# A change to a kernel

A Trainium2 kernel in raw Bass. Each change is traced through the code before it is run; then its result is given, and at the end why.

## The inputs

From the reference program:

~~~python
kernel_name = 'mk_perceiver_d4_seqx_r4_002b12'
~~~

The reference program's inputs, by name, type and shape:

~~~text
x: float32 [8, 64, 256]
ctx_1024: float32 [8, 1601, 256]
fside_SxS2_0: float32 [64, 1601]
mask_Bx1xSxS2_bk0: bool [8, 1, 64, 1601]
mask_BxS2_bk0: bool [8, 1601]
L0_xattn_W_pts: float32 [256, 16]
L0_xattn_b_pts: float32 [16]
L0_xattn_W_w: float32 [256, 16]
L0_xattn_b_w: float32 [16]
L0_xattn_W_k: float32 [256, 256]
L0_xattn_b_k: float32 [256]
L0_xattn_W_v: float32 [256, 256]
L0_xattn_b_v: float32 [256]
L0_xattn_W_o: float32 [256, 256]
L0_xattn_b_o: float32 [256]
L0_attn_w_qkv: float32 [768, 256]
L0_attn_b_qkv: float32 [768]
L0_attn_w_out: float32 [256, 256]
L0_attn_b_out: float32 [256]
L0_ffn_Wr: float32 [256, 8]
L0_ffn_br: float32 [8]
L0_ffn_W_up: float32 [4, 256, 682]
L0_ffn_b_up: float32 [4, 682]
L0_ffn_W_down: float32 [8, 682, 256]
L0_ffn_b_down: float32 [8, 256]
L1_xattn_W_q: float32 [256, 256]
L1_xattn_W_k: float32 [256, 256]
L1_xattn_W_v: float32 [256, 256]
L1_xattn_W_proj: float32 [256, 256]
L1_xattn_b_proj: float32 [256]
L1_attn_ln0_g: float32 [256]
L1_attn_ln0_b: float32 [256]
L1_attn_pre_g: float32 [256]
L1_attn_pre_b: float32 [256]
L1_attn_post_g: float32 [256]
L1_attn_post_b: float32 [256]
L1_attn_tm_decay: float32 [1024]
L1_attn_tm_first: float32 [1024]
L1_attn_tm_mix_k: float32 [256]
L1_attn_tm_mix_v: float32 [256]
L1_attn_tm_mix_r: float32 [256]
L1_attn_tm_Wk: float32 [256, 1024]
L1_attn_tm_Wv: float32 [256, 1024]
L1_attn_tm_Wr: float32 [256, 1024]
L1_attn_tm_Wo: float32 [1024, 256]
L1_attn_cm_mix_k: float32 [256]
L1_attn_cm_mix_r: float32 [256]
L1_attn_cm_Wk: float32 [256, 1024]
L1_attn_cm_Wv: float32 [1024, 256]
L1_attn_cm_Wr: float32 [256, 256]
L1_ffn_w_freq_real: float32 [256, 256]
L1_ffn_w_freq_imag: float32 [256, 256]
L1_ffn_bias: float32 [256]
L2_xattn_g1: float32 [256]
L2_xattn_b1: float32 [256]
L2_xattn_g2: float32 [256]
L2_xattn_b2: float32 [256]
L2_xattn_Wq: float32 [256, 1024]
L2_xattn_Wkv: float32 [256, 2048]
L2_xattn_Wout: float32 [1024, 256]
L2_attn_rkv_w: float32 [1536, 256]
L2_attn_out_w: float32 [256, 512]
L2_attn_time_decay: float32 [256]
L2_attn_time_first: float32 [256]
L2_attn_time_decay_rev: float32 [256]
L2_attn_time_first_rev: float32 [256]
L2_ffn_router_w: float32 [8, 256]
L2_ffn_expert_gate: float32 [8, 256, 512]
L2_ffn_expert_up: float32 [8, 256, 512]
L2_ffn_expert_down: float32 [8, 512, 256]
L2_ffn_shared_gate: float32 [256, 512]
L2_ffn_shared_up: float32 [256, 512]
L2_ffn_shared_down: float32 [512, 256]
L3_xattn_Wq: float32 [256, 256]
L3_xattn_bq: float32 [256]
L3_xattn_Wk: float32 [256, 256]
L3_xattn_Wv: float32 [256, 256]
L3_xattn_Wo: float32 [256, 256]
L3_xattn_bo: float32 [256]
L3_xattn_scale_mul_log: float32 [1, 16, 1, 1]
L3_attn_Wq: float32 [256, 1024]
L3_attn_Wk: float32 [256, 256]
L3_attn_Wv: float32 [256, 256]
L3_attn_Wo: float32 [1024, 256]
L3_ffn_gate_w: float32 [32, 256]
L3_ffn_gate_bias: float32 [32]
L3_ffn_w_gate: float32 [32, 128, 256]
L3_ffn_w_up: float32 [32, 128, 256]
L3_ffn_w_down: float32 [32, 256, 128]
L3_ffn_sh_gate: float32 [256, 256]
L3_ffn_sh_up: float32 [256, 256]
L3_ffn_sh_down: float32 [256, 256]
~~~

## The kernel

This version passes the check below. Parts that the changes do not touch are left out, as marked.

~~~python
from contextlib import ExitStack
import concourse.bass as bass
from concourse import mybir
F32 = mybir.dt.float32
F16 = mybir.dt.float16
I32 = mybir.dt.int32
U32 = mybir.dt.uint32
U8 = mybir.dt.uint8
BF16 = mybir.dt.bfloat16
ALU = mybir.AluOpType
ACT = mybir.ActivationFunctionType
AX = mybir.AxisListType
P = 128
B, S, D = 8, 64, 256
# ... lines 15 to 51 left out
        self.X = self.sb(ctx, "X", [P, NT, D])
# ... lines 53 to 59 left out
        self.dve_link = Link(self.sem("dve_link"))
        self.act_link = Link(self.sem("act_link"))
        self.pool_link = Link(self.sem("pool_link"))
# ... lines 63 to 79 left out
def rsqrt(nc, link, out, v, tmp):
    link(nc.vector.tensor_scalar(tmp.bitcast(I32), v.bitcast(I32), 1, None, ALU.logical_shift_right))
    link(nc.vector.tensor_scalar(out.bitcast(I32), tmp.bitcast(I32), -1, RSQRT_SEED, ALU.mult, ALU.add))
    for _ in range(3):
        link(nc.vector.scalar_tensor_tensor(tmp, out, -0.5, out, ALU.mult, ALU.mult))
        link(nc.vector.tensor_tensor(tmp, tmp, v, ALU.mult))
        link(nc.vector.scalar_tensor_tensor(out, tmp, 1.5, out, ALU.add, ALU.mult))
class Norm:
    def __init__(self, k, ctx, name, n=NT):
# ... lines 89 to 93 left out
        self.tmp = k.sb(ctx, name + "_tmp", [P, n])
        self.rstd = k.sb(ctx, name + "_rstd", [P, n])
    def run(self, nc, link, dst, src, part=P, steps=("moments", "inverse", "scaling"), paced=None):
# ... lines 97 to 103 left out
        if "inverse" in steps:
# ... lines 105 to 111 left out
            rsqrt(nc, link, self.rstd[0:part, :], self.var[0:part, :], self.tmp[0:part, :])
# ... lines 113 to 176 left out
def layer_0_xattn(k):
# ... lines 178 to 195 left out
    with ExitStack() as c:
# ... lines 197 to 233 left out
        norm = Norm(k, c, "l0x_norm")
# ... lines 235 to 239 left out
        with nc.Block() as block:
# ... lines 241 to 353 left out
            def _(act):
                act.preload_act_table_set("exp_and_others")
# ... lines 356 to 362 left out
                st.end(nc.scalar.activation(zw[:], zw[:], ACT.Exp), "weights_exp")
# ... lines 364 to 372 left out
                def weigh(t):
                    act.wait_ge(scored, t + 1)
                    nc.scalar.activation(att[:], below[:], ACT.Exp, scale=float(D) ** -0.5).then_inc(att_exp, 1)
# ... lines 376 to 398 left out
            def _(dve):
# ... lines 400 to 442 left out
                def score(n):
# ... lines 444 to 505 left out
                for n in range(NT * PAIRS):
# ... lines 507 to 509 left out
                    score(n)
# ... lines 511 to 530 left out
        self.wl = sb("w_qkv_l", [P, NC, 3 * D], F16)
        self.b = sb("b_qkv", [P, 3 * D])
        self.w_o = sb("w_o", [P, NC, D])
        self.b_o = sb("b_o", [P, D])
        self.loaded, self.rest_loaded = k.sem("l0a_w_loaded"), k.sem("l0a_rest_loaded")
        self.high_made, self.split_made = k.sem("l0a_w_high"), k.sem("l0a_w_split")
    def load(self, sp):
        ins = self.k.ins
        sp.dma_start(self.w[:], chunked(ins["L0_attn_w_qkv_t"])).then_inc(self.loaded, 16)
        sp.dma_start(self.b[:], row(ins["L0_attn_b_qkv"]).to_broadcast([P, 3 * D])).then_inc(self.rest_loaded, 16)
        sp.dma_start(self.w_o[:], chunked(ins["L0_attn_w_out_t"])).then_inc(self.rest_loaded, 16)
        sp.dma_start(self.b_o[:], row(ins["L0_attn_b_out"]).to_broadcast([P, D])).then_inc(self.rest_loaded, 16)
    RESTS = 16 * 3
    def split_high(self, act):
        act.wait_ge(self.loaded, 16)
        self.k.nc.scalar.activation(self.wh[:], self.w[:], ACT.Copy, scale=self.SCALE).then_inc(self.high_made, 1)
    def split_low(self, dve):
        dve.wait_ge(self.high_made, 1)
        self.k.nc.vector.scalar_tensor_tensor(self.wl[:], self.w[:], self.SCALE, self.wh[:], ALU.mult,
                                              ALU.subtract).then_inc(self.split_made, 1)
def layer_0_attn(k):
    nc, PS, w = k.nc, k.PS, k.l0a_weights
    DH = D // H
    R = H // 2
    HB = B // 2
    HT = NT // 2
    ROOM = S
    GAIN = 64.0
    TOP = GAIN * GAIN
    OUT = DH + 2
    HALF_PI = 1.5707963267948966
    SIGN_BIT, HALF_BITS = 0x80000000, 0x3F000000
    sem = lambda n: k.sem("l0a_" + n)
    paced = sem("paced")
    normed, turned, x_high, x_low = sem("normed"), sem("turned"), sem("x_high"), sem("x_low")
    qk_made, qk_biased, squared, scaled = sem("qk_made"), sem("qk_biased"), sem("squared"), sem("scaled")
    qk_high, stacked_high, stacked_low = sem("qk_high"), sem("stacked_high"), sem("stacked_low")
    blank, fill_made, q_filled, k_filled = sem("blank"), sem("fill_made"), sem("q_filled"), sem("k_filled")
    scored, clipped, signed = sem("scored"), sem("clipped"), sem("signed")
    logs, ratio, angle, distance, score = sem("logs"), sem("ratio"), sem("angle"), sem("distance"), sem("score")
    v_made, spread, attended = sem("v_made"), sem("spread"), sem("attended")
    o_ready, o_turned, o_copied, projected, biased = (sem("o_ready"), sem("o_turned"), sem("o_copied"),
                                                      sem("projected"), sem("biased"))
    with ExitStack() as c:
        sb = lambda n, shape, dt=F32: k.sb(c, "l0a_" + n, shape, dt)
        pair = lambda n, shape, dt=F32: [sb(f"{n}{h}", shape, dt) for h in range(2)]
        xn = sb("xn", [P, NT, D])
        xh = sb("xh", [P, NC, TOK], F16)
        xl = sb("xl", [P, NC, TOK], F16)
        qk = pair("qk", [P, 2, HT, D])
        sq = pair("sq", [P, 2, HT, D])
        n2 = sb("n2", [P, 2, 2 * HT * H])
        rn = sb("rn", [P, 2, 2 * HT * H])
        rtmp = sb("rtmp", [P, 2, 2 * HT * H])
        qn = pair("qn", [P, 2, HT, D])
        q16 = pair("q16", [P, 2, HT, D], F16)
        stack = pair("stack", [P, 2, HT, H, ROOM])
        turn = pair("turn", [P, 2, R, HT * P], F16)
        cos = sb("cos", [P, B, R * S])
        a = sb("a", [P, B, R * S])
        g = sb("g", [P, B, R * S])
        nc_inv = sb("nc_inv", [P, B, R])
        v_rows = sb("v_rows", [P, B, R, DH])
        v_out = sb("v_out", [P, B, R, 2, OUT])
        floor = sb("floor", [P, NT, H])
        o = sb("o", [P, NT, H, DH])
        oT = sb("oT", [P, NT, NC, P])
        one = sb("one", [P, 1])
        far = sb("far", [P, 1])
        norm = Norm(k, c, "l0a_norm")
        flat = lambda t: t[:].rearrange("p a t d -> p (a t d)")
        few = lambda t, p0, p1: t[:, 2 * p0:2 * p1, :].rearrange("p b n -> p (b n)")
        mine = lambda t, h: t[:, h * HB:(h + 1) * HB, :].rearrange("p b n -> p (b n)")
        UNITS = ((0, 2), (2, 3), (3, 4))
        FILL_BANK, SCORE_BANK, OUT_BANK = (6, 7, 0, 1), (2, 4, 6, 0), (2, 3, 6, 7)
        SPARE = 5
        V_BANK, TURN_BANK, PROJ_BANK = 4, (0, 1, 2), (4, 5, 3)
        with nc.Block() as block:
            @block.gpsimd
            def _(pool):
                link = k.pool_link.on(pool)
                for h in range(2):
                    link(nc.gpsimd.memset(stack[h][:, :, :, :, 3 * DH:].rearrange("p a t h d -> p (a t h) d"), 0.0))
                link(nc.gpsimd.memset(v_out[:], 0.0))
                for half in range(2):
                    at = slice(half * S, (half + 1) * S)
                    link(nc.gpsimd.memset(v_out[at, :, :, half, OUT - 1].rearrange("p b r -> p (b r)"), 1.0))
                pool.sem_inc(blank, 1)
                pool.wait_ge(normed, 1)
                pool.wait_ge(w.rest_loaded, w.RESTS)
                nc.gpsimd.tensor_tensor(k.X[:], k.X[:], w.b_o[:].unsqueeze(1).to_broadcast([P, NT, D]),
                                        ALU.add).then_inc(biased, 1)
            @block.tensor
            def _(pe):
                k.warm_through_norm(pe, paced, SPARE)
                pe.wait_ge(normed, 1)
                for h in range(2):
                    for j in range(NC):
                        for t in range(HT):
                            last = nc.tensor.transpose(PS[:, 6 + h, (j * HT + t) * P:(j * HT + t + 1) * P],
                                                       xn[:, h * HT + t, j * P:(j + 1) * P], k.ident[:])
                    last.then_inc(turned, 1)
                def project(out, t, at):
                    terms = [(x, m, j) for x, m in ((xh, w.wh), (xh, w.wl), (xl, w.wh)) for j in range(NC)]
                    for i, (x, m, j) in enumerate(terms):
                        last = nc.tensor.matmul(out, x[:, j, t * P:(t + 1) * P], m[:, j, at], start=(i == 0),
                                                stop=(i == len(terms) - 1))
                    return last
                k.warm(SPARE, 4)
                pe.wait_ge(w.split_made, 1)
                for t in range(NT):
                    pe.wait_ge(x_low, t // HT + 1)
                    project(PS[:, t, :], t, slice(0, 2 * D)).then_inc(qk_made, 1)
                def wait_filled(n):
                    if n < 8:
                        pe.wait_ge((q_filled, k_filled)[n % 2], n // 2 + 1)
                    else:
                        pe.wait_ge(q_filled, n - 8 + 5)
                def fill(n):
                    h, f = n // 8, n % 8
                    t, at, side = f // 4, (f // 2 % 2) * 4, f % 2
                    if n >= 4:
                        wait_filled(n - 4)
                    elif n >= 2:
                        pe.wait_ge(qk_biased, n - 1)
                    for i in range(4):
                        last = nc.tensor.transpose(
                            PS[:, FILL_BANK[n % 4], i * P:(i + 1) * P],
                            stack[h][:, side, t, 2 * (at + i):2 * (at + i + 1), :].rearrange("p g d -> p (g d)"),
                            k.ident[:])
                    last.then_inc(fill_made, 1)
                def scores(b):
                    h, at = b // HB, slice(b % HB * S, (b % HB + 1) * S)
                    for r in range(R):
                        for half in range(2):
                            rows = slice(half * S, half * S + 3 * DH)
                            last = nc.tensor.matmul(
                                PS[half * S:(half + 1) * S, SCORE_BANK[b // 2] + b % 2, r * S:(r + 1) * S],
                                turn[h][rows, 1, r, at], turn[h][rows, 0, r, at], start=True, stop=True)
                    return last
                pe.wait_ge(qk_biased, NT)
                k.warm(SPARE, 8)
                pe.wait_ge(squared, 2)
                k.warm(SPARE, 10)
                pe.wait_ge(scaled, 1)
                k.warm(SPARE, 12)
                pe.wait_ge(blank, 1)
                for h in range(2):
                    pe.wait_ge(stacked_high, h + 1)
                    pe.wait_ge(stacked_low, h + 1)
                    if h == 0:
                        for n in range(6):
                            fill(n)
                        pe.wait_ge(qk_biased, NT)
                        pe.wait_ge(q_filled, 2)
                        pe.wait_ge(k_filled, 2)
                        scores(0)
                        fill(6)
                        fill(7)
                        scores(1).then_inc(scored, 1)
                        pe.wait_ge(q_filled, 4)
                        pe.wait_ge(k_filled, 4)
                        scores(2)
                        scores(3).then_inc(scored, 1)
                    else:
                        for n in range(8, 16):
                            fill(n)
                        wait_filled(15)
                        scores(4)
                        scores(5).then_inc(scored, 1)
                        scores(6)
                        scores(7).then_inc(scored, 1)
# ... lines 703 to 706 left out
                pe.wait_ge(distance, 2)
                k.warm(SPARE, 8)
                pe.wait_ge(score, 1)
                k.warm(SPARE, 9)
                for u, (p0, p1) in enumerate(UNITS):
                    pe.wait_ge(spread, u + 1)
                    if u == 1:
                        pe.wait_ge(signed, 2)
                    for b in range(2 * p0, 2 * p1):
                        for r in range(R):
                            last = nc.tensor.matmul(
                                PS[b % 2 * S:(b % 2 + 1) * S, OUT_BANK[b // 2], r * 2 * OUT:(r + 1) * 2 * OUT],
                                a[:, b, r * S:(r + 1) * S], v_out[:, b, r, :, :].rearrange("p g d -> p (g d)"),
                                start=True, stop=True)
                        if b < 2 * p1 - 1:
                            k.warm(SPARE, 1)
                    last.then_inc(attended, 1)
                def turn_out(u):
                    pe.wait_ge(o_ready, u + 1)
                    for t in range(*UNITS[u]):
                        for j in range(NC):
                            src = o[:, t, j * H // 2:(j + 1) * H // 2, :].rearrange("p h d -> p (h d)")
                            last = nc.tensor.transpose(PS[:, TURN_BANK[u], (t % HT * NC + j) * P:(t % HT * NC + j + 1) * P],
                                                       src, k.ident[:])
                    last.then_inc(o_turned, 1)
                def project_out(u):
                    pe.wait_ge(o_copied, u + 1)
                    for t in range(*UNITS[u]):
                        for j in range(NC):
                            last = nc.tensor.matmul(PS[:, PROJ_BANK[u], t % HT * D:(t % HT + 1) * D], oT[:, t, j, :], w.w_o[:, j, :],
                                                    start=(j == 0), stop=(j == NC - 1))
                    last.then_inc(projected, 1)
                pe.wait_ge(w.rest_loaded, w.RESTS)
                k.warm(SPARE, 4)
                turn_out(0)
                turn_out(1)
                project_out(0)
                project_out(1)
                turn_out(2)
                project_out(2)
            @block.scalar
            def _(act):
                link = k.act_link.on(act)
                halves = lambda h: slice(h * HT * P, (h + 1) * HT * P)
                for h in range(2):
                    act.wait_ge(turned, h + 1)
                    nc.scalar.activation(xh[:, :, halves(h)], PS[:, 6 + h, :].rearrange("p (c n) -> p c n", c=NC),
                                         ACT.Copy).then_inc(x_high, 1)
                def square(h):
                    act.wait_ge(qk_biased, (h + 1) * HT)
                    nc.scalar.activation(flat(sq[h]), flat(qk[h]), ACT.Square).then_inc(squared, 1)
                def high(h):
                    act.wait_ge(scaled, h + 1)
                    nc.scalar.activation(flat(q16[h]), flat(qn[h]), ACT.Copy, scale=GAIN).then_inc(qk_high, 1)
                    act.wait_ge(qk_high, h + 1)
                    each = lambda side: q16[h][:, side, :, :].rearrange("p t (h d) -> p (t h) d", d=DH).unsqueeze(
                        2).to_broadcast([P, HT * H, 2, DH])
                    slots = lambda side: stack[h][:, side, :, :, :].rearrange("p t h d -> p (t h) d")
                    nc.scalar.activation(slots(0)[:, :, 0:2 * DH].rearrange("p n (x d) -> p n x d", x=2), each(0), ACT.Copy)
                    nc.scalar.activation(slots(1).rearrange("p n (x y d) -> p n x y d", x=2, y=2)[:, :, :, 0, :], each(1),
                                         ACT.Copy).then_inc(stacked_high, 1)
                def fill(n):
                    h, f = n // 8, n % 8
                    t, at = f // 4, (f // 2 % 2) * 4
                    act.wait_ge(fill_made, n + 1)
                    nc.scalar.activation(turn[h][:, f % 2, at:at + 4, t * P:(t + 1) * P],
                                         PS[:, FILL_BANK[n % 4], :].rearrange("p (r n) -> p r n", r=4),
                                         ACT.Copy).then_inc(q_filled, 1)
                def both_logs(h):
                    act.wait_ge(clipped, h + 1)
                    nc.scalar.activation(mine(g, h), mine(a, h), ACT.Ln, bias=one[:], scale=-1.0 / TOP).then_inc(logs, 1)
                    act.wait_ge(logs, 2 * h + 1)
                    nc.scalar.activation(mine(a, h), mine(a, h), ACT.Ln, bias=one[:], scale=1.0 / TOP).then_inc(logs, 1)
                square(0)
                square(1)
                high(0)
                fill(0)
                fill(2)
                high(1)
                fill(4)
                fill(6)
                for n in range(8, 16):
                    fill(n)
                both_logs(0)
                both_logs(1)
                for h in range(2):
                    act.wait_ge(ratio, h + 1)
                    link(nc.scalar.activation(mine(g, h), mine(g, h), ACT.Exp, scale=0.5))
                for h in range(2):
                    nc.scalar.activation(mine(g, h), mine(g, h), ACT.Arctan).then_inc(angle, 1)
                for h in range(2):
                    act.wait_ge(distance, h + 1)
                    link(nc.scalar.activation(mine(g, h), mine(g, h), ACT.Ln, bias=far[:], scale=4.0))
                for p0, p1 in UNITS:
                    nc.scalar.activation(few(a, p0, p1), few(g, p0, p1), ACT.Exp, scale=-3.2).then_inc(score, 1)
                for u, (t0, t1) in enumerate(UNITS):
                    act.wait_ge(o_turned, u + 1)
                    at = slice(t0 % HT * D, t0 % HT * D + (t1 - t0) * D)
                    nc.scalar.activation(oT[:, t0:t1, :, :].rearrange("p t c n -> p (t c n)"), PS[:, TURN_BANK[u], at],
                                         ACT.Copy).then_inc(o_copied, 1)
            @block.vector
            def _(dve):
                link = k.dve_link.on(dve)
                v = nc.vector
                v.memset(one[:], 1.0)
                v.memset(far[:], 1.0 + HALF_PI)
                norm.run(nc, link, xn, k.X, paced=paced).then_inc(normed, 1)
                for h in range(2):
                    at = slice(h * HT * P, (h + 1) * HT * P)
                    dve.wait_ge(x_high, h + 1)
                    v.tensor_tensor(xl[:, :, at], PS[:, 6 + h, :].rearrange("p (c n) -> p c n", c=NC), xh[:, :, at],
                                    ALU.subtract).then_inc(x_low, 1)
                dve.wait_ge(w.rest_loaded, w.RESTS)
                def bias(t):
                    dve.wait_ge(qk_made, t + 1)
                    halved = lambda x: x.rearrange("p (a d) -> p a d", a=2)
                    v.scalar_tensor_tensor(qk[t // HT][:, :, t % HT, :], halved(PS[:, t, :]), 1.0 / w.SCALE,
                                           halved(w.b[:, 0:2 * D]), ALU.mult, ALU.add).then_inc(qk_biased, 1)
                heads = lambda x: flat(x).rearrange("p (n d) -> p n d", d=DH)
                def sums(h):
                    dve.wait_ge(squared, h + 1)
                    link(v.tensor_reduce(n2[:, h, :], heads(sq[h]), AX.X, ALU.add))
                def inverses():
                    every = lambda x: x[:].rearrange("p h n -> p (h n)")
                    link(v.tensor_scalar(every(n2), every(n2), 1e-24, None, ALU.max))
                    rsqrt(nc, link, every(rn), every(n2), every(rtmp))
                def scale(h):
                    v.tensor_tensor(heads(qn[h]), heads(qk[h]), rn[:, h, :].unsqueeze(2).to_broadcast([P, 2 * HT * H, DH]),
                                    ALU.mult).then_inc(scaled, 1)
                def low(h):
                    dve.wait_ge(qk_high, h + 1)
                    for side, slot in ((0, 2), (1, 1)):
                        part = lambda x: x[h][:, side, :, :].rearrange("p t (h d) -> p (t h) d", d=DH)
                        last = v.scalar_tensor_tensor(
                            stack[h][:, side, :, :, slot * DH:(slot + 1) * DH].rearrange("p t h d -> p (t h) d"), part(qn),
                            GAIN, part(q16), ALU.mult, ALU.subtract)
                    last.then_inc(stacked_low, 1)
                def fill_k(n):
                    h, f = n // 8, n % 8
                    t, at = f // 4, (f // 2 % 2) * 4
                    dve.wait_ge(fill_made, n + 1)
                    v.tensor_copy(turn[h][:, 1, at:at + 4, t * P:(t + 1) * P],
                                  PS[:, FILL_BANK[n % 4], :].rearrange("p (r n) -> p r n", r=4)).then_inc(k_filled, 1)
                def clip(h):
                    for p in (2 * h, 2 * h + 1):
                        dve.wait_ge(scored, p + 1)
                        last = v.tensor_scalar(few(cos, p, p + 1),
                                               PS[:, SCORE_BANK[p]:SCORE_BANK[p] + 2, :].rearrange("p b n -> p (b n)"),
                                               -(1.0 - 1e-7) * TOP, (1.0 - 1e-7) * TOP, ALU.max, ALU.min)
                    link(last)
                    v.tensor_scalar(mine(a, h).bitcast(U32), mine(cos, h).bitcast(U32), SIGN_BIT - 1, None,
                                    ALU.bitwise_and).then_inc(clipped, 1)
                    dve.wait_ge(clipped, h + 1)
                def sign(h):
                    v.tensor_scalar(mine(cos, h).bitcast(U32), mine(cos, h).bitcast(U32), SIGN_BIT, HALF_BITS,
                                    ALU.bitwise_and, ALU.bitwise_or).then_inc(signed, 1)
                bias(0)
                bias(1)
                bias(2)
                sums(0)
                bias(3)
                sums(1)
                inverses()
                scale(0)
                scale(1)
                low(0)
                fill_k(1)
                fill_k(3)
                low(1)
                fill_k(5)
                fill_k(7)
                clip(0)
                sign(0)
                clip(1)
                sign(1)
                for h in range(2):
                    dve.wait_ge(logs, 2 * h + 2)
                    v.tensor_tensor(mine(g, h), mine(g, h), mine(a, h), ALU.subtract).then_inc(ratio, 1)
# ... lines 885 to 900 left out
                for u, (p0, p1) in enumerate(UNITS):
                    dve.wait_ge(score, u + 1)
                    at = slice(2 * p0, 2 * p1)
                    n = 2 * (p1 - p0) * R
                    inv = nc_inv[:, at, :].rearrange("p b r -> p (b r)")
                    link(v.tensor_reduce(inv, few(a, p0, p1).rearrange("p (n s) -> p n s", s=S), AX.X, ALU.add))
# ... lines 907 to 916 left out
                for u, (t0, t1) in enumerate(UNITS):
# ... lines 918 to 927 left out
                for u, (t0, t1) in enumerate(UNITS):
# ... lines 929 to 932 left out
def layer_0_ffn(k):
# ... lines 934 to 954 left out
    with ExitStack() as c:
# ... lines 956 to 980 left out
        norm = Norm(k, c, "l0f_norm")
        with nc.Block() as block:
# ... lines 983 to 1092 left out
            def _(act):
# ... lines 1094 to 1096 left out
                st.end(nc.scalar.activation(zr[:], zr[:], ACT.Exp), "exped")
# ... lines 1098 to 1162 left out
class ContextRows:
# ... lines 1164 to 1173 left out
        self.norm = Norm(k, self.ctx, "l2x_row_norm", n=self.TILES)
# ... lines 1175 to 1192 left out
        v, norm = self.k.nc.vector, self.norm
# ... lines 1194 to 1200 left out
    def inverse(self, link):
        norm = self.norm
        link(self.k.nc.vector.tensor_scalar(norm.var[:], norm.mv[:, :, 1], LN_EPS, None, ALU.add))
        rsqrt(self.k.nc, link, norm.rstd[:], norm.var[:], norm.tmp[:])
    def weigh(self, dve, link, b, j):
        v, norm, vec = self.k.nc.vector, self.norm, self.vec
# ... lines 1207 to 1236 left out
        norm = Norm(k, c, "l1f_norm")
# ... lines 1238 to 1310 left out
        self.scale = sb("scale", [P, 1])
# ... lines 1312 to 1327 left out
        link = self.k.pool_link.on(pool)
# ... lines 1329 to 1404 left out
def layer_2_ffn(k):
# ... lines 1406 to 1408 left out
    st = Stages(k.sem("l2f_stage"), ["xn", "xn_psum", "xn_t", "xn_low", "logits", "top", "score", "scaled", "scaled_psum",
# ... lines 1410 to 1412 left out
    with ExitStack() as c:
# ... lines 1414 to 1421 left out
        score = k.sb(c, "l2f_score", [P, NT])
# ... lines 1423 to 1426 left out
        norm = Norm(k, c, "l2f_norm")
        units = ExpertUnits(k, c, "l2f", ins["L2_ffn_units"], E * PER, PER)
        N, SH = units.total, units.shared
        with nc.Block() as block:
# ... lines 1431 to 1435 left out
            def _(pool):
# ... lines 1437 to 1441 left out
                st.end(nc.gpsimd.tensor_copy(where_f[:], where[:, :, 0]), "score")
# ... lines 1443 to 1470 left out
            def _(act):
# ... lines 1472 to 1476 left out
                st.wait(act, "score")
                link = k.act_link.on(act)
                link(nc.scalar.activation(score[:], best[:, :, 0], ACT.Sigmoid))
                for t in range(NT):
                    last = nc.scalar.activation(xn[:, t, :], xn[:, t, :], ACT.Copy, scale=score[:, t:t + 1])
# ... lines 1482 to 1496 left out
            def _(dve):
# ... lines 1498 to 1513 left out
                st.wait(dve, "score")
# ... lines 1515 to 1543 left out
        before = k.sb(c, "l3f_before", [P, G, G])
# ... lines 1545 to 1552 left out
        norm = Norm(k, c, "l3f_norm")
# ... lines 1554 to 1663 left out
def layer_1_attn(k):
# ... lines 1665 to 1673 left out
    normed, turned, xn_made, mixed = sem("normed"), sem("turned"), sem("xn_made"), sem("mixed")
# ... lines 1675 to 1681 left out
    with ExitStack() as c:
# ... lines 1683 to 1695 left out
        tmp = k.sb(c, "l1a_tmp", [P, TOK])
# ... lines 1697 to 1709 left out
        norm = Norm(k, c, "l1a_norm")
# ... lines 1711 to 1726 left out
        with nc.Block() as block:
# ... lines 1728 to 1827 left out
            def _(act):
                act.wait_ge(small_loaded, SMALL)
                decays.wait(act, "starts")
                nc.scalar.activation(first[:], first[:], ACT.Exp)
                decays.end(nc.scalar.activation(decay[:], decay[:], ACT.Exp), "rate")
                decays.wait(act, "rate")
                decays.end(nc.scalar.activation(decay[:], decay[:], ACT.Exp, scale=-1.0), "decay")
# ... lines 1835 to 1845 left out
                def exp_k(j):
                    act.wait_ge(clamped, j + 1)
                    nc.scalar.activation(kk[:, j % 2, :], kk[:, j % 2, :], ACT.Exp).then_inc(k_exp, 1)
# ... lines 1849 to 1872 left out
            def _(dve):
# ... lines 1874 to 1883 left out
                rsqrt(nc, link, norm.rstd[:], norm.var[:], norm.tmp[:])
# ... lines 1885 to 1919 left out
                    if j >= 2:
                        dve.wait_ge(den_made, j - 1)
                    v.tensor_tensor_scan(sum_k[:, j % 2, :], fade[:, j, :], kj, 0.0, ALU.mult, ALU.add).then_inc(k_summed, 1)
                    if j >= 1:
                        invert(j - 1)
                    dve.wait_ge(kv_read, j + 1)
                    if j >= 2:
                        dve.wait_ge(num_made, j - 1)
                    v.tensor_tensor_scan(sum_kv[:, j % 2, :], fade[:, j, :], kv[:, j % 2, :], 0.0, ALU.mult,
                                         ALU.add).then_inc(kv_summed, 1)
                invert(J - 1)
                dve.wait_ge(time_mixed, 1)
                for h in range(2):
                    half = y[:, 2 * h:2 * h + 2, :].rearrange("p t d -> p (t d)")
                    last = v.tensor_tensor(half, half, PS[:, h, :], ALU.add)
                link(last)
                norm.run(nc, link, z, y, paced=paced).then_inc(normed, 1)
                dve.wait_ge(xn_made, 2)
                mixing(link, ("cm_mix_k", "cm_mix_r"), (mix["k"], mix["r"]))
                flat = lambda a: a[:].rearrange("p t d -> p (t d)")
                link(v.scalar_tensor_tensor(flat(k.X), flat(k.X), 0.5, flat(y), ALU.add, ALU.add))
                dve.wait_ge(receptance, 1)
                link(v.scalar_tensor_tensor(flat(k.X), flat(sig), 0.5, flat(k.X), ALU.mult, ALU.add))
                dve.wait_ge(values, 1)
                v.tensor_tensor(flat(k.X), flat(k.X), PS[:, 4:6, :].rearrange("p b n -> p (b n)"), ALU.add)
def layer_2_attn(k):
    nc, PS, ins = k.nc, k.PS, k.ins
    HIGH = 1e38
    GROUPS = 2 * NC
    st = Stages(k.sem("l2a_stage"), ["xn_psum", "added"])
    rates_loaded, w_loaded, w_o_loaded = (k.sem(f"l2a_{s}_loaded") for s in ("rates", "w", "w_o"))
    filled, paced, scaled, turned_act, turned_dve = (k.sem(f"l2a_{s}") for s in ("filled", "paced", "scaled",
                                                                                "turned_act", "turned_dve"))
    grown, ruled = k.sem("l2a_grown"), k.sem("l2a_ruled")
    made, key_copied, val_copied, gated = (k.sem(f"l2a_{s}") for s in ("made", "key_copied", "val_copied", "gated"))
    compared, decayed, blended = (k.sem(f"l2a_{s}") for s in ("compared", "decayed", "blended"))
    summed, inverted, finished, projected = (k.sem(f"l2a_{s}") for s in ("summed", "inverted", "finished",
                                                                         "projected"))
    KEY_BANK, VAL_BANK, GATE_BANK, OUT_BANK, WARM_BANK = (2, 4), (3, 5), (6, 7, 0, 1), 0, 7
    R, K, V = range(3)
    with ExitStack() as c:
        sb = lambda name, shape, dt=F32: k.sb(c, "l2a_" + name, shape, dt)
        w = sb("w", [P, NC, 6 * D])
        w_o = sb("w_o", [P, GROUPS, D])
        rate = sb("rate", [P, GROUPS])
        fall = sb("fall", [P, GROUPS])
        extra = sb("extra", [P, GROUPS])
        less = sb("less", [P, GROUPS])
        none = sb("none", [P, P], F16)
        xn = sb("xn", [P, NT, D])
        xnT = sb("xnT", [P, NC, TOK])
        fresh = sb("fresh", [P, TOK])
        step = sb("step", [P, GROUPS, TOK])
        gate = sb("gate", [P, GROUPS, TOK])
        key = sb("key", [P, 2, TOK])
        val = sb("val", [P, 2, TOK])
        top = sb("top", [P, 1 + TOK])
        above = sb("above", [P, 2, TOK])
        keep = sb("keep", [P, 2, TOK])
        new = sb("new", [P, 2, 2, TOK])
        old_part = sb("old_part", [P, 2, TOK])
        new_part = sb("new_part", [P, 2, 2, TOK])
        state = sb("state", [P, 1 + 2 * TOK])
        mixed = sb("mixed", [P, 2, TOK])
        total = sb("total", [P, GROUPS, 2, TOK])
        outT = sb("outT", [P, GROUPS, TOK])
        norm = Norm(k, c, "l2a_norm")
        ahead = lambda g: slice(None, None, -1) if g >= NC else slice(None)
        parts = lambda g: (slice(0, TOK),) if g < GROUPS - 1 else (slice(0, TOK // 2), slice(TOK // 2, TOK))
        with nc.Block() as block:
            @block.sync
            def _(sp):
                for d, end in enumerate(("", "_rev")):
                    at = slice(d * NC, (d + 1) * NC)
                    sp.dma_start(rate[:, at], ins[f"L2_attn_time_decay{end}_columns"]).then_inc(rates_loaded, 16)
                    sp.dma_start(extra[:, at], ins[f"L2_attn_time_first{end}_columns"]).then_inc(rates_loaded, 16)
                sp.dma_start(w[:], chunked(ins["L2_attn_rkv_w_t"])).then_inc(w_loaded, 16)
                sp.dma_start(w_o[:], chunked(ins["L2_attn_out_w_t"])).then_inc(w_o_loaded, 16)
            @block.gpsimd
            def _(pool):
                link = k.pool_link.on(pool)
                v = nc.gpsimd
                link(v.memset(fresh[:], 0.0))
                v.memset(fresh[:].rearrange("p (b s) -> p b s", s=S)[:, :, 0:1], -HIGH)
                v.memset(key[:].rearrange("p g (b s) -> p g b s", s=S)[:, :, :, 0:1], HIGH)
                v.memset(top[:, 0:1], 0.0)
                v.memset(state[:, 0:1], 0.0)
                v.memset(none[:], 0.0).then_inc(filled, 1)
            @block.tensor
            def _(pe):
                k.warm_through_norm(pe, paced, WARM_BANK)
                for t in range(NT):
                    pe.wait_ge(scaled, t + 1)
                    for ch in range(NC):
                        last = nc.tensor.transpose(PS[:, ch, t * P:(t + 1) * P], xn[:, t, ch * P:(ch + 1) * P],
                                                   k.ident[:])
                st.end(last, "xn_psum")
                k.warm(WARM_BANK, 3)
                pe.wait_ge(w_loaded, 16)
                def make(g, which, bank):
                    d, ch = divmod(g, NC)
                    at = (3 * d + which) * D + ch * P
                    for j in range(NC):
                        if g == 0 and which == K:
                            pe.wait_ge((turned_act, turned_dve)[j], 1)
                        last = nc.tensor.matmul(PS[:, bank, :], w[:, j, at:at + P], xnT[:, j, :], start=(j == 0),
                                                stop=(j == NC - 1))
                    last.then_inc(made, 1)
                for g in range(2):
                    make(g, K, KEY_BANK[g])
                for g in range(2):
                    make(g, V, VAL_BANK[g])
                for g in range(GROUPS):
                    make(g, R, GATE_BANK[g])
                for g in range(2, GROUPS):
                    pe.wait_ge(compared, g - 1)
                    make(g, K, KEY_BANK[g % 2])
                    pe.wait_ge(val_copied, g - 1)
                    make(g, V, VAL_BANK[g % 2])
                pe.wait_ge(gated, 1)
                pe.wait_ge(filled, 1)
                for bank in range(2):
                    nc.tensor.matmul(PS[:, OUT_BANK + bank, :], none[:], k.hot[:], start=True, stop=False)
                pe.wait_ge(w_o_loaded, 16)
                def put_out(g, t):
                    last = g == GROUPS - 1
                    to = PS[:, OUT_BANK + t // 2, (t % 2) * D:(t % 2 + 1) * D]
                    return nc.tensor.matmul(to, outT[:, g, t * P:(t + 1) * P], w_o[:, g, :], start=False,
                                            stop=last and t % 2 == 1)
                for g in range(GROUPS - 1):
                    pe.wait_ge(finished, g + 1)
                    for t in range(NT):
                        put_out(g, t)
                pe.wait_ge(summed, GROUPS)
                k.warm(WARM_BANK, 8)
                for i in range(2):
                    pe.wait_ge(finished, GROUPS + i)
                    put_out(GROUPS - 1, 2 - 2 * i)
                    put_out(GROUPS - 1, 3 - 2 * i).then_inc(projected, 1)
            @block.scalar
            def _(act):
                link = k.act_link.on(act)
                act.preload_act_table_set("natural_log_exp_and_others")
                act.wait_ge(rates_loaded, 16 * 4)
                nc.scalar.activation(rate[:], rate[:], ACT.Exp).then_inc(grown, 1)
                st.wait(act, "xn_psum")
                nc.scalar.activation(xnT[:, 0, :], PS[:, 0, :], ACT.Copy).then_inc(turned_act, 1)
                made_key = (1, 2, 9, 11)
                made_val = (3, 4, 10, 12)
                def take_key(g):
                    act.wait_ge(made, made_key[g])
                    if g >= 2:
                        act.wait_ge(compared, g - 1)
                    apart = lambda ap: ap.rearrange("p (b s) -> p b s", s=S)[:, :, 1:S]
                    nc.scalar.activation(apart(key[:, g % 2, :]), apart(PS[:, KEY_BANK[g % 2], ahead(g)]),
                                         ACT.Copy).then_inc(key_copied, 1)
                def take_val(g):
                    act.wait_ge(made, made_val[g])
                    if g >= 2:
                        act.wait_ge(summed, g - 1)
                    nc.scalar.activation(val[:, g % 2, :], PS[:, VAL_BANK[g % 2], ahead(g)],
                                         ACT.Copy).then_inc(val_copied, 1)
                def decay(g):
                    a, keep_g, new_g = above[:, g % 2, :], keep[:, g % 2, :], new[:, g % 2, 1, :]
                    act.wait_ge(compared, g + 1)
                    if g >= 2:
# ... lines 2086 to 2088 left out
                    nc.scalar.activation(keep_g, keep_g, ACT.Exp, scale=-1.0)
                    nc.scalar.activation(new_g, new_g, ACT.Exp, scale=-1.0).then_inc(decayed, 1)
                def blend(g):
# ... lines 2092 to 2094 left out
                    nc.scalar.activation(old_g, old_g, ACT.Exp, scale=-1.0)
                    nc.scalar.activation(new_g, new_g, ACT.Exp, scale=-1.0).then_inc(blended, 1)
                def invert(g):
                    act.wait_ge(summed, g + 1)
                    for at in parts(g):
                        link(nc.scalar.activation(total[:, g, 1, at], total[:, g, 1, at], ACT.Ln))
                        nc.scalar.activation(total[:, g, 1, at], total[:, g, 1, at], ACT.Exp,
# ... lines 2102 to 2116 left out
                act.preload_act_table_set("natural_log_exp_and_others")
# ... lines 2118 to 2219 left out
        nc, link = self.k.nc, self.k.pool_link.on(pool)
# ... lines 2221 to 2225 left out
def layer_3_attn(k):
# ... lines 2227 to 2230 left out
    HB = B // 2
# ... lines 2232 to 2236 left out
    paced, normed, turned, x_high, x_low = sem("paced"), sem("normed"), sem("turned"), sem("x_high"), sem("x_low")
# ... lines 2238 to 2244 left out
    with ExitStack() as c:
# ... lines 2246 to 2266 left out
        norm = Norm(k, c, "l3a_norm")
        rows = lambda a: a.rearrange("p (r s) -> p r s", s=S)
        S_BANK, T_BANK, PV_BANK, Y_BANK, Q_BANK = (4, 5), 6, 7, 2, (0, 1)
        with nc.Block() as block:
# ... lines 2271 to 2290 left out
            def _(pe):
# ... lines 2292 to 2308 left out
                def queries(h, pair):
# ... lines 2310 to 2315 left out
                    if h == 1 and pair >= 2:
                        pe.wait_ge(q_high, HB + pair - 1)
                        pe.wait_ge(q_low, HB + pair - 1)
# ... lines 2319 to 2321 left out
                def scores(b):
                    h, at = b // HB, slice(b % HB * S, (b % HB + 1) * S)
# ... lines 2324 to 2329 left out
                    if b % HB == 0:
                        pe.wait_ge(q_high, HB * (h + 1))
                        pe.wait_ge(q_low, HB * (h + 1))
# ... lines 2333 to 2395 left out
            def _(act):
                act.preload_act_table_set("exp_and_others")
# ... lines 2398 to 2402 left out
                def query(h, pair):
                    act.wait_ge(q_made, HB * h + pair + 1)
# ... lines 2405 to 2407 left out
                def exp(b):
                    act.wait_ge(shifted, b + 1)
                    nc.scalar.activation(p[:, b, :], p[:, b, :], ACT.Exp, scale=1.0 / (Q_GAIN * K_GAIN)).then_inc(exped, 1)
# ... lines 2411 to 2444 left out
            def _(dve):
# ... lines 2446 to 2453 left out
                def query(h, pair):
                    dve.wait_ge(q_high, HB * h + pair + 1)
# ... lines 2456 to 2493 left out
                for b in range(2, B):
                    shift(b)
                    weigh(b)
                    if b == HB + 1:
# ... lines 2498 to 2508 left out
def context_attention(k, name, normed, finished, later=None):
# ... lines 2510 to 2594 left out
    with ExitStack() as c_:
# ... lines 2596 to 2632 left out
        norm = Norm(k, c_, name + "_norm")
# ... lines 2634 to 2662 left out
        with nc.Block() as block:
# ... lines 2664 to 2938 left out
            def _(act):
                act.preload_act_table_set("natural_log_exp_and_others" if normed else "exp_and_others")
# ... lines 2941 to 2951 left out
                def item(it):
# ... lines 2953 to 2957 left out
                    elif kind == "Y":
                        if normed:
                            q_scales.wait(act, "exp_in")
                            q_scales.end(nc.scalar.activation(qn2[:], qn2[:], ACT.Exp), "exp")
# ... lines 2962 to 2989 left out
                    elif kind == "I":
# ... lines 2991 to 2995 left out
                        nc.scalar.activation(n2[:, at:at + n], n2[:, at:at + n], ACT.Exp, scale=-0.5).then_inc(inverse, 1)
# ... lines 2997 to 3035 left out
                def exp(b, m, g):
# ... lines 3037 to 3047 left out
                    nc.scalar.activation(to, of, ACT.Exp, scale=1.0 / S_SCALE).then_inc(exp_done, 1)
# ... lines 3049 to 3222 left out
def layer_2_xattn(k):
# ... lines 3224 to 3274 left out
    with ExitStack() as c_:
# ... lines 3276 to 3311 left out
        norm = Norm(k, c_, "l2x_norm")
        for layer in ("l1x", "l1a", "l1f"):
            k.retire(layer)
        with nc.Block() as block:
# ... lines 3316 to 3502 left out
            def _(act):
# ... lines 3504 to 3522 left out
                def exp(u):
                    act.wait_ge(scored, u + 1)
                    nc.scalar.activation(sc[:], sc[:], ACT.Exp, bias=shift[:, u % 2:u % 2 + 1], scale=1.0 / S_SCALE,
# ... lines 3526 to 3570 left out
                act.preload_act_table_set("exp_and_others")
# ... lines 3572 to 3597 left out
            def _(dve):
# ... lines 3599 to 3616 left out
                def score(u):
# ... lines 3618 to 3663 left out
                def unit(b, r):
# ... lines 3665 to 3667 left out
                    if u + 2 < U:
                        score(u + 2)
# ... lines 3670 to 3683 left out
                rsqrt(nc, link, norm.rstd[:], norm.var[:], norm.tmp[:])
# ... lines 3685 to 3700 left out
                score(0)
# ... lines 3702 to 3706 left out
                score(1)
# ... lines 3708 to 3780 left out
def build(nc, ins, out, which=None):
# ... lines 3782 to 3799 left out
~~~

## The check

Each version is built for the chip and then run in the instruction-level simulator with its race detector on. The run must end, and the outputs must be finite and agree with the reference within bounds. A version can fail by a data race, a semaphore race, a deadlock, NaN or inf, wrong values, a read of memory that it has not written, or a refusal by the build. The simulator fills memory that was never written with NaN and refuses most reads of bytes that still belong to an earlier tile. The race detector takes semaphore waits and drains, with what follows from them, as order. Queue order serves between TensorE's matmuls and transposes, except in the row-tile case below; on another engine it does not order a compute instruction's write after an earlier compute instruction's read, whatever the distance. It also counts as data races, when nothing orders them, two engines on one PSUM bank and 32-partition quadrant, reads included; two matmuls from different row tiles of one tiling mode into one bank and quadrant; and two Pool instructions in which different Q7 cores both read or both write the same 16 partitions, the cores being counted from each operand's start partition. A wait on an engine's compute instruction covers its earlier compute instructions. Most reads of SBUF or PSUM bytes last written under another tensor's name are refused, padding included.

## Change 1, to the kernel above

~~~diff
--- before.py
+++ after.py
@@ -2000,6 +2000,7 @@
                 link = k.pool_link.on(pool)
                 v = nc.gpsimd
                 link(v.memset(fresh[:], 0.0))
+                link(v.tensor_tensor(norm.tmp[:], k.X[:, 0, 0:4], k.X[:, 1, 0:4], ALU.pow))
                 v.memset(fresh[:].rearrange("p (b s) -> p b s", s=S)[:, :, 0:1], -HIGH)
                 v.memset(key[:].rearrange("p g (b s) -> p g b s", s=S)[:, :, :, 0:1], HIGH)
                 v.memset(top[:, 0:1], 0.0)
~~~

### Trace

1. The diff has one hunk, in `layer_2_attn`, Pool block. It adds, after `link(v.memset(fresh[:], 0.0))`, a linked `nc.gpsimd.tensor_tensor` with `ALU.pow`. It writes `norm.tmp[:]` and reads `k.X[:, 0, 0:4]` and `k.X[:, 1, 0:4]`. It uses the semaphore `pool_link`. No PSUM bank, allocation or other count changes.

2. Shapes and placement. `Norm(k, c, "l2a_norm")` takes `n=NT`, and `self.tmp = k.sb(ctx, name + "_tmp", [P, n])`. TOK is B*S = 8*64 = 512 and NT is 512/128 = 4, so `tmp` is [128, 4] fp32. Each input is [128, 4] from `X`, [P, NT, D], with tiles 0 and 1 inside NT and columns 0..3 inside D = 256. The three operands agree, all lie in SBUF and start at partition 0. The Pool limit on PSUM is not touched. Bounds and space close, since no tensor is added.

3. Is `ALU.pow` legal as a Pool `tensor_tensor` operation? The Trainium skill does not say; its GPSIMD page treats `tensor_tensor` with add and names no refusal of pow. This stays a small open risk of a build refusal, with nothing printed that points to one.

4. Are the bytes of `X` written before the read, under that name? `k.X` is the residual; `layer_1_attn` ends with `v.tensor_tensor(flat(k.X), flat(k.X), PS[:, 4:6, :]..., ALU.add)` on DVE. That is in an earlier `nc.Block()`, and DVE's own norm in this layer also depends on it. The source is written memory. The later write of `X` in this layer follows the projection: PE waits `filled >= 1`, incremented by the last Pool memset, before opening the output banks, and `projected` comes after that. A wait on a Pool compute instruction covers its earlier compute instructions, so an update of `X` that uses that projection is ordered after the new read. No race is found on `X` as a source.

5. Pool neighbours. The preceding memset of `fresh` is linked and shares no bytes with the new instruction. The following memset writes `fresh[..., 0:1]`, also disjoint. The new link adds one increment and one wait on `pool_link`, in the same way as the line above. The last memset still gives `filled` exactly 1, so its wait in PE is met as before. Nothing in the cycle of waits grows: Pool waits only on itself here.

6. Who else touches `norm.tmp`? `Norm.run` with its default steps ("moments", "inverse", "scaling") runs `rsqrt(nc, link, self.rstd[0:part, :], self.var[0:part, :], self.tmp[0:part, :])`. Inside, the first line writes `tmp.bitcast(I32)` from `v`, and the second reads it to make the seed. Each of three rounds then writes `tmp` by `scalar_tensor_tensor`, reads and rewrites it by `tensor_tensor`, and reads it for `out`. All are on `nc.vector`. The last round reads `tmp` once more.

7. Does DVE run this in layer 2's attention? The DVE block is in lines left out. `k.warm_through_norm(pe, paced, WARM_BANK)` and the per-tile `pe.wait_ge(scaled, t + 1)` on `xn` before the transposes show the norm running in this block. The norm's inverse is made through `tmp` by the printed `rsqrt` call.

8. Is there an order between Pool's write and those DVE accesses? Pool before DVE would need an order such as a DVE wait on `filled` or `pool_link` before the inverse. The printed wait on `filled` is in PE, after `gated >= 1`, long after `xn` was turned. A DVE wait for the scan's initial columns could be placed among the left-out lines, but the norm does not need it. DVE before Pool would need a wait in the Pool block: the printed block is complete and has none besides its own link. Pool is therefore free to write `tmp` while DVE is between its write and its read. The `link` of each engine orders only that engine's own chain. The engines have separate instruction streams, joined only through semaphores, as the Trainium skill's architecture overview states. This suspicion does not close: write against write and write against read on [128, 4] of `l2a_norm_tmp`.

9. Values. `X` has both signs in general, so pow of a negative base with a fractional exponent gives NaN in `tmp`. `rsqrt` overwrites all of `tmp` before its first read, so if Pool comes first the NaN is dead; if Pool comes in between, `rstd` becomes NaN. Pool issues this after one small memset, while DVE computes moments first, so in simulated time the value most likely dies. NaN on the way is a secondary risk.

10. Ranking. The unordered access to `norm.tmp` by Pool and DVE holds on every timing, since no wait in the printed Pool block or in `rsqrt` joins them. NaN and a refusal of pow stand behind it. The forecast is a data race report on `l2a_norm_tmp`.

Verdict before the run: it fails with a data race (chance of passing: 4 in 100).

### Result

The version failed with a data race.

~~~text
RaceCondition: Single-core race (core 0)
WRITE(l2a_norm_tmp) without proper synchronization with prior op WRITE(l2a_norm_tmp) which is Pool instruction #253, but this WRITE is only synchronized with Pool instructions through #251.
Prior Instruction I-19056 :  PL TensorTensor wait:S[pool_link]>=50 out=[dt.float32@l2a_norm_tmp_set:[[4, 128], [1, 4]]] in=[dt.float32@X_set:[[1024, 128], [1, 4]], dt.float32@X_set+256:[[1024, 128], [1, 4]]] op=AluOpType.pow  update:S[pool_link]++1
Current Instruction I-19281 : DVE TensorScalarPtr wait:S[dve_link]>=624 out=[dt.int32@l2a_norm_tmp_set:[[4, 128], [1, 4]]] in=[dt.int32@l2a_norm_var_set:[[4, 128], [1, 4]], 1] op0=AluOpType.logical_shift_right reverse0=False op1=AluOpType.bypass reverse1=False apply_transpose=False is_tensor_scalar_addr=False is_scalar_tensor_tensor=False is_tensor_tensor_scan=False negate_second_output=False  update:S[dve_link]++1
~~~

## Trying a fix

Step 8 of the trace found this fault: nothing orders Pool against DVE on `norm.tmp`. The prior write is Pool #253, I-19056, the `pow`. The current write is I-19281, the first `tensor_scalar` of `rsqrt`, with Pool synchronized only through #251. A tile of its own removes the sharing.

~~~diff
--- before.py
+++ after.py
@@ -1985,4 +1985,5 @@
         outT = sb("outT", [P, GROUPS, TOK])
         norm = Norm(k, c, "l2a_norm")
+        power = sb("power", [P, NT])
         ahead = lambda g: slice(None, None, -1) if g >= NC else slice(None)
         parts = lambda g: (slice(0, TOK),) if g < GROUPS - 1 else (slice(0, TOK // 2), slice(TOK // 2, TOK))
@@ -2001,5 +2002,5 @@
                 v = nc.gpsimd
                 link(v.memset(fresh[:], 0.0))
-                link(v.tensor_tensor(norm.tmp[:], k.X[:, 0, 0:4], k.X[:, 1, 0:4], ALU.pow))
+                link(v.tensor_tensor(power[:], k.X[:, 0, 0:4], k.X[:, 1, 0:4], ALU.pow))
                 v.memset(fresh[:].rearrange("p (b s) -> p b s", s=S)[:, :, 0:1], -HIGH)
                 v.memset(key[:].rearrange("p g (b s) -> p g b s", s=S)[:, :, :, 0:1], HIGH)
~~~

`power` is written by Pool alone, so DVE's `rsqrt` keeps `norm.tmp` to itself, and a NaN from `pow` reaches no reader. The reads of `k.X` stay before the memset that raises `filled`, so the later update of `X` through the projection remains ordered. No wait is added, so no deadlock can arise. The new risk is 16 bytes per partition, where likely room is left. A pass is expected. Chance of passing: 92 in 100.

The patched version passed the check.

The run confirms that a tile written by Pool alone ends the race, that `pow` builds, and that the added tile fits; the patched version was not run on a chip. It cures the fault without new order. It gives up only the destination: the result no longer lands in `norm.tmp`. A Pool wait on `scaled` at `NT` before the `pow` would likely order it too, but rests on left-out DVE lines.

## Why change 1 failed

The rule is that two engines may access the same bytes, at least one of them writing, only where a semaphore wait or a drain orders them, since the architecture overview of the Trainium skill gives each engine its own instruction stream. Before the change, DVE was the only engine shown using this scratch, so its own link was enough.

A chip is exposed too. If the `pow` lands between a write of `tmp` in `rsqrt` and the read of that value, the seed or a later round is wrong. In likely timing Pool finishes first and its value is overwritten, but nothing guarantees this (not run).

The trace in hindsight. The forecast was right, and step 8 decided it. Step 9 is too broad in saying that `rstd` becomes NaN whenever Pool comes in between: the second line of `rsqrt` reads `tmp` as I32, so a NaN there gives a wrong seed rather than a NaN by that read; the float reads in the rounds carry the NaN on. Steps 7 and 8 rested on the DVE block, which is left out; the message settles that DVE runs `rsqrt` on this scratch without a wait that covers the `pow`. Step 3's doubt about a refusal is settled: the patched version keeps the `pow` and passed. It also keeps both reads of `X` in their place, so the pass bears out step 4, which leaned on unseen DVE lines. The NaN of step 9 in `norm.tmp` was not tested, since the patched version writes the result where nothing reads it.

To carry over. When an added instruction writes another engine's scratch tensor, look for waits or drains that put each of the owner's accesses to those bytes before the write or after it, and check that the write destroys no value still to be read; a link on which only its own engine waits gives no such order.
